# A change to a kernel

A Trainium2 kernel in raw Bass. Each change is traced through the code before it is run; then its result is given, and at the end why.

## The inputs

The reference program's inputs, by name, type and shape:

~~~text
L0_attn_x: float32 [2, 2048, 256]
L0_attn_W_attn: float32 [256, 768]
L0_attn_b_attn: float32 [768]
L0_attn_W_proj: float32 [256, 256]
L0_attn_b_proj: float32 [256]
L0_attn_omega: float32 [16, 128]
L0_ffn_Wg: float32 [4, 256]
L0_ffn_bg: float32 [4]
L0_ffn_Wi: float32 [1024, 256]
L0_ffn_Wo: float32 [256, 1024]
L0_ffn_A: float32 [4, 4, 256]
L0_ffn_B: float32 [4, 1024, 4]
L0_c: float32 [2, 256]
L0_wmod: float32 [256, 1536]
~~~

## The kernel

This version passes the check below. Parts that the changes do not touch are left out, as marked.

~~~python
from contextlib import ExitStack
import concourse.bass as bass
from concourse import mybir
P = 128
B, SEQ, C = 2, 2048, 256
H, DH, M = 16, 16, 128
F, E, R = 1024, 4, 4
T = 512
NT = T // P
KT = C // P
FT = F // P
NB = B * SEQ // T
BLOCKS_PER_ROW = SEQ // T
PAIRS = H // 2
GROUP = 4
GROUPS = H // GROUP
VA = P // GROUP
PAIR_ROWS = 2 * DH
XROWS = 3 * PAIR_ROWS + 4
LORA = E * R
LROWS = 96
LOGIT_ROW = 96
EPS_LN = 1e-5
EPS_DEN = 1e-6 * M
Q_SCALE = DH ** -0.5
TILES = 6
RUN = TILES // 2
RING = 3
PAD = -3.0e38
AHEAD = {0: 1, 1: 1, 2: 2, 3: 1, 5: 1, 6: 1, 7: 1, 8: 1, 9: 2, 10: 1}
assert sum(AHEAD.values()) == 2 * TILES
HALF = PAIRS // 2
def qk_columns(j):
# ... lines 34 to 40 stand in the diff
F32 = mybir.dt.float32
F32R = mybir.dt.float32r
CONSTS = {"ident": P, "causal": P, "headsum": VA, "prio": E, "expert": 2}
class Signal:
    def __init__(self, sem, per):
        self.sem, self.per = sem, per
    def at(self, n, c):
# ... lines 48 to 55 stand in the diff
            return ctx.enter_context(nc.sbuf_tensor(name, shape, dt))
        def sig(name, per=0):
            return Signal(ctx.enter_context(nc.semaphore(name)), per)
        const = sb("const", [P, sum(CONSTS.values())])
# ... lines 60 to 63 left out
        ident, causal, headsum, prio, expert = (cols[name] for name in CONSTS)
        wa_r, wa_l = sb("wa_r", [P, KT, 3 * C], F32R), sb("wa_l", [P, KT, 3 * C], F32R)
        wi_r, wi_l = sb("wi_r", [P, KT, F], F32R), sb("wi_l", [P, KT, F], F32R)
        wo_r, wo_l = sb("wo_r", [P, FT, C], F32R), sb("wo_l", [P, FT, C], F32R)
        wp_ga = sb("wp_ga", [P, B, KT, C])
        low_t = sb("low_t", [P, KT, P])
        lora_w, lora_d = sb("lora_w", [LROWS, F], F32R), sb("lora_d", [LROWS, F], F32R)
        omega_x = sb("omega_x", [XROWS, 2 * M], F32R)
        qk_bias = sb("qk_bias", [P, 4])
# ... lines 73 to 81 left out
        cT, sT = sb("cT", [P, KT, B]), sb("sT", [P, KT, B])
# ... lines 83 to 89 left out
        norm_r, norm_l = sb("norm_r", [P, T], F32R), sb("norm_l", [P, T], F32R)
        xq = sb("xq", [XROWS, 2, HALF, 2, T], F32R)
        v_ones = sb("v_ones", [P, NT, H, VA])
        phq = sb("phq", [P, 2, GROUP, T])
        phkT = sb("phkT", [P, 2, 2, T])
        am_phk = sb("am_phk", [P, 3, GROUP, T])
        am = am_phk[:, 0]
        prod_sb = sb("prod_sb", [P, NT, 2, P])
        s_sb = sb("s_sb", [P, NT, P])
        oT_sb = s_sb
        state = sb("state", [P, 2, GROUPS, P])
        den, rden = sb("den", [P, NT, GROUP]), sb("rden", [P, NT, GROUP])
# ... lines 102 to 108 stand in the diff
        wsum, w1 = sb("wsum", [P, NT]), sb("w1", [P, NT])
        pair_q = [phq[:, i // 2, 2 * (i % 2):2 * (i % 2) + 2] for i in range(4)]
# ... lines 111 to 113 left out
        g, rho = phq[:, 1], am[:, 3]
        yT = phkT[:, 0]
        y = tg[:].rearrange("p b (t c) -> p (b t) c", t=2)
        g_r, g_l = qk_r[:, 0:3], qk_l[:, 0:3]
        r2, lg = am[:, 0:2], am[:, 2]
        low = am_phk[0:LROWS, 2, 0]
        h_f = am_phk[:, 1, 0:2]
        flat = lambda ap: ap.rearrange("p a t -> p (a t)")
        wmod_raw = [[flat(phq[:, 0])[:, 2 * k * C:2 * (k + 1) * C] for k in range(KT)],
# ... lines 123 to 136 stand in the diff
        ring = [bank(f"ring{i}") for i in range(4)]
        pa = [bank("pa0"), bank("pa1")]
        prod = ctx.enter_context(nc.psum_tensor("prod", [P, NT, 2, P], F32))
        pb = [prod[:, 2 * b:2 * b + 2].rearrange("p c k m -> p (c k m)") for b in range(2)]
        turn = ring[RING][:].rearrange("p (c m) -> p c m", c=NT)
# ... lines 142 to 151 stand in the diff
        ld_cond, ld_x, ld_const = sig("ld_cond"), [sig("ld_x0"), sig("ld_x1")], sig("ld_const")
# ... lines 153 to 166 stand in the diff
        hT_ps, hT_r, hT_parts = sig("hT_ps", 2), sig("hT_r", 4), sig("hT_parts", 2)
        qk_ps, sq_ready = sig("qk_ps", 4), sig("sq_ready", 4)
        qk_split = sig("qk_split", 4)
# ... lines 170 to 174 left out
        v_ps, v_done = sig("v_ps", 2), sig("v_done", 2)
        proj_ps, exp_done = sig("proj_ps", PAIRS * TILES), sig("exp_done", PAIRS * TILES)
# ... lines 177 to 193 left out
        z1_ps, r1_done, z2_ps = sig("z1_ps", FT), sig("r1_done", FT), sig("z2_ps", FT)
        r2_done, g_sum, g_high, g_low = (sig(name, FT) for name in ("r2_done", "g_sum", "g_high", "g_low"))
        wo_mm, wo_first, fin = sig("wo_mm", FT), sig("wo_first", 1), sig("fin", 2)
# ... lines 197 to 199 left out
        out_rows = out.rearrange("b (n t p) c -> (b n) p t c", p=P, t=NT)
        def block_rows(rows, n):
            return rows[n] if isinstance(n, int) else rows[bass.ds(n, 1)].rearrange("o p t c -> p (o t) c")
        def over_tiles(row, k):
            return row.rearrange("p (o w) -> p o w", o=1).broadcast_to([P, k, row.shape[1]])
        def lora_cols(tile, half):
            return tile.rearrange("r (p h t) -> r h t p", h=2, t=LORA_TILES)[:, half]
        def last_bc(ap, k):
            return ap.broadcast_to([ap.shape[0], ap.shape[1], k])
        block = ctx.enter_context(nc.Block())
        @block.sync
        def _(sp):
            def load(signal, *pairs):
# ... lines 213 to 240 stand in the diff
            sp.sem_inc(scaled.sem, scaled.per)
            def send(n, j):
                wait(sp, qk_split, n, j + 1)
                for part, src in enumerate((qk_r, qk_l)):
                    sp.dma_start(parts_out[part, j // 2, :, j % 2], src[:, j, :].bitcast(F32)).then_inc(qk_out[j // 2].sem, 16)
            def send_norms(n, half):
                for part, src in enumerate((norm_r, norm_l)):
                    for kind in range(2):
                        row = (2 * half + kind) * VA
                        sp.dma_start(norms_out[half, part, :, :, kind].rearrange("a i t -> (a i) t"),
                                     src[row:row + 2 * GROUP, :].bitcast(F32)).then_inc(norm_out[half].sem, 16)
            def fetch_qk(n, half, pairs, signal):
                wait(sp, qk_out[half], n, qk_out[half].per)
# ... lines 254 to 257 left out
            def fetch_norms(n, half, pairs, signal):
                wait(sp, norm_out[half], n, norm_out[half].per)
# ... lines 260 to 263 left out
            def first_front():
                send(0, 0)
                send(0, 1)
                wait(sp, norm_split, 0, 1)
# ... lines 268 to 272 left out
                wait(sp, norm_split, 0, 2)
# ... lines 274 to 278 left out
            def next_front(n):
# ... lines 280 to 284 left out
                wait(sp, norm_split, n, 2)
# ... lines 286 to 290 left out
            def load_xr(n):
                wait(sp, read_ps, n, GROUPS - 1)
                sp.dma_start(xr[:], block_rows(x_rows, n)).then_inc(xr_loaded.sem, 16)
            def ffn_stores(n):
                dst = block_rows(out_rows, n)
                for b in range(2):
                    wait(sp, fin, n, b + 1)
                    sp.dma_start(dst[:, 2 * b:2 * b + 2, :],
                                 tg[:, b, :].rearrange("p (t c) -> p t c", t=2)).then_inc(out_done.sem, 16)
            first_front()
            sp.wait_ge(wp_done.sem, B)
            sp.sem_inc(tok_free.sem, 1)
            with sp.Fori(0, NB - 1) as i:
                wait(sp, tok_free, i, 1)
                sp.dma_start(tok[:], block_rows(x_rows, i + 1)).then_inc(x_loaded.sem, 16)
# ... lines 306 to 310 left out
            wait(sp, out_done, NB, out_done.per)
        @block.tensor
        def _(pe):
# ... lines 314 to 317 left out
            def setup_mods(step):
                pe.wait_ge(ld_mod[step].sem, 16 * KT)
# ... lines 320 to 329 left out
                mm.then_inc(mods_ps.sem, 1)
            def setup_gate(q):
# ... lines 332 to 336 left out
                mm.then_inc(gates_ps.sem, 1)
            def transpose1(n, after=None):
                for ready in hn_ready:
                    wait(pe, ready, n, ready.per)
                for k in range(KT):
                    if after is not None:
                        wait(pe, exp_done, after, PAIRS * TILES - RING + k + 1)
# ... lines 344 to 367 left out
            def values(n, halves=range(2)):
                for t in (2 * b + c for b in halves for c in range(2)):
                    dst = pb[t // 2][:, t % 2 * C:(t % 2 + 1) * C]
                    tt = slice(t * P, (t + 1) * P)
                    for k in range(KT):
                        mm = split3(dst, h_r[:, k, tt], h_l[:, k, tt],
# ... lines 374 to 408 stand in the diff
                        wait(pe, moved[0], n, moved[0].per)
# ... lines 410 to 418 stand in the diff
                        wait(pe, exp_done, n, tile - RING + 1)
                    if k < 4:
                        mm = pe.matmul(dst[:], omega_x[:, k // 2 * M:(k // 2 + 1) * M], xq[:, p // HALF, p % HALF, k % 2, :],
                                       start=True, stop=True)
                    else:
                        for c in range(2):
                            t = (2 * (k - 4) + c) * P
                            mm = pe.matmul(dst[:, c * 2 * M:(c + 1) * 2 * M], xq[:, p // HALF, p % HALF, 1, t:t + P], omega_x[:],
                                           start=True, stop=True)
                    mm.then_inc(proj_ps.sem, 1)
            def scores(n, q, a):
                if q:
                    wait(pe, exp_done, n, q * TILES + 2 * a + 2)
                if q == 0:
                    wait(pe, exp_done, n, 2 * TILES)
# ... lines 434 to 442 left out
            def products(n, gr):
                if gr == 0:
                    wait(pe, v_done, n, 2)
                wait(pe, am_done, n, GROUP * (gr + 1))
                wait(pe, exp_done, n, 2 * TILES * (gr + 1))
# ... lines 448 to 462 left out
            def state_reads(n, gr):
                wait(pe, s_step, n, (NT + 1) * (gr + 1))
                for c in range(NT):
                    for j in range(GROUP):
                        rows = slice(j * VA, (j + 1) * VA)
                        mm = pe.matmul(turn[rows, c, :], s_sb[:, c, rows], query(2 * gr + j // 2)[:, j % 2, c * P:(c + 1) * P],
                                       start=True, stop=True)
                mm.then_inc(read_ps.sem, 1)
            def out_transpose(n, gr):
                wait(pe, oT_added, n, gr + 1)
                for c in range(NT):
                    mm = pe.transpose(turn[:, c, :], oT_sb[:, c, :], ident)
                mm.then_inc(o_ps.sem, 1)
            def attend(n, front_next):
# ... lines 477 to 483 stand in the diff
                features(n, 2, second)
                scores(n, 1, 1)
                features(n, 3, first)
                products(n, 0)
                features(n, 3, second)
# ... lines 489 to 491 left out
                features(n, 4, first)
                scores(n, 3, 0)
                features(n, 4, second)
# ... lines 495 to 533 left out
            def projection(n, front_next):
                if front_next:
                    wait(pe, qk_split, n + 1, 2)
# ... lines 537 to 556 left out
            def ffn_head(n, front_next):
                if front_next:
                    wait(pe, qk_split, n + 1, 4)
# ... lines 560 to 581 left out
                rows = slice(LOGIT_ROW, LOGIT_ROW + E)
# ... lines 583 to 603 left out
            def experts(n, front_next):
                tile = 0
                if front_next:
                    wait(pe, v_done, n + 1, 2)
# ... lines 608 to 653 left out
            pe.wait_ge(ld_mod[1].sem, 16 * KT)
            setup_gate(0)
            norms(0, 1)
# ... lines 657 to 687 stand in the diff
                    qk(n + 1, 3, [0])
                y_transpose(n, 1)
                projection(n, front_next)
                if front_next:
                    qk(n + 1, 3, [1])
                    values(n + 1)
# ... lines 694 to 698 left out
            attend(NB - 1, False)
            after_attend(NB - 1, False)
# ... lines 701 to 707 stand in the diff
                qk = slice(0, 2 * C)
                for k in range(KT):
                    act.activation(wa_r[:, k, qk], wa_raw[k][:, qk], ACT.Copy, scale=Q_SCALE).then_inc(wa_high.sem, 1)
            def setup_values():
                v = slice(2 * C, 3 * C)
                for k in range(KT):
                    act.activation(wa_r[:, k, v], wa_raw[k][:, v], ACT.Copy).then_inc(wa_high.sem, 1)
            def setup_bias():
                act.wait_ge(ld_qkb.sem, 16)
                act.activation(qk_bias[:], qk_bias[:], ACT.Copy, scale=Q_SCALE).then_inc(set_act.sem, 1)
            def setup_gate(q):
                act.wait_ge(gates_ps.sem, q + 1)
                act.activation((ga_rows, gb_rows)[q], pb[q].rearrange("p (b c) -> p b c", b=B),
                               ACT.Copy).then_inc(gates_sb.sem, 1)
# ... lines 722 to 726 left out
            def front_hT(n):
                wait(act, mod1_set, n, 1)
                for k in range(KT):
                    wait(act, hT_ps, n, k + 1)
                    for dst in (h_f, h_r):
                        act.activation(dst[:, k, :], ring[k][:], ACT.Identity, bias=mod1_now[:, KT + k:KT + k + 1],
                                       scale=mod1_now[:, k:k + 1]).then_inc(hT_r.sem, 1)
            def front_qk(n, j):
                wait(act, qk_ps, n, j + 1)
                col = j % 2 * 2 + j // 2
                act.activation(qk_r[:, j, :], qk_bank[j][:], ACT.Identity, bias=qk_bias[:, col:col + 1])
                act.activation(qk_sq[:, j, :], qk_bank[j][:], ACT.Square,
                               bias=qk_bias[:, col:col + 1]).then_inc(sq_ready.sem, 1)
            def front_norm(n, half):
                wait(act, norm_mm, n, half + 1)
                rows = slice(2 * half * VA, 2 * (half + 1) * VA)
                act.activation(norm_r[rows], norm_bank[half][rows], ACT.Copy).then_inc(norm_full.sem, 1)
# ... lines 744 to 764 stand in the diff
                        c = 2 * (k - 4) * P
                        dst = am_phk[:, 1 + slot, 2 * (q % 2):2 * (q % 2) + 2, c:c + 2 * P]\
                            .rearrange("p a (c m) -> p c a m", c=2)
                        src = bank_of[:].rearrange("p (c a m) -> p c a m", c=2, a=2)
                    else:
                        dst = (query(q)[:, k // 2, :], phkT[:, q % 2, k // 2, :])[k % 2]
                        src = bank_of[:]
                    act.activation(dst, src, ACT.Exp).then_inc(exp_done.sem, 1)
            def attend(n, front_next):
                def copy(gr):
                    wait(act, prod_ps, n, 2 * gr + 1)
                    if gr:
                        wait(act, oT_added, n, gr)
                    act.activation(prod_sb[:, 0:2].rearrange("p c k m -> p (c k m)"), pb[0],
                                   ACT.Copy).then_inc(copied[0].sem, 1)
# ... lines 780 to 783 left out
                act.wait_ge(wp_done.sem, B)
# ... lines 785 to 797 left out
            def y_copy(n):
                for k in range(KT):
                    wait(act, yT_ps, n, k + 1)
                    act.activation(yT[:, k, :], y_bank[k], ACT.Copy).then_inc(yT_done.sem, 1)
            def ffn(n, front_next):
# ... lines 803 to 813 left out
                for k in range(KT):
                    wait(act, h2_full[k], n, 1)
                    act.activation(h_r[:, k, :], h_f[:, k, :], ACT.Copy).then_inc(h2_r.sem, 1)
# ... lines 817 to 819 left out
                act.activation(lg, ring[2][:], ACT.Copy).then_inc(lg_done.sem, 1)
                act.activation(low.bitcast(F32R), ring[2][0:LROWS, :], ACT.Copy).then_inc(low_high.sem, 1)
# ... lines 822 to 824 left out
                for f in range(FT + 3):
# ... lines 826 to 830 left out
                    if f == 0:
                        wait(act, rho_ps, n, 1)
                        act.activation(rho, pa[1][:], ACT.Copy).then_inc(rho_done.sem, 1)
                    if front_next and f > 0:
                        for _ in range(AHEAD.get(f, 0) + (AHEAD[0] if f == 1 else 0)):
                            features(n + 1, tile // TILES, [tile % TILES])
                            tile += 1
                    if 1 <= f <= FT:
# ... lines 839 to 845 left out
                        act.activation(g_r[:, k % 3, :], g[:, k % 4, :], ACT.Copy).then_inc(g_high.sem, 1)
            setup()
# ... lines 848 to 853 stand in the diff
            front_norm(0, 0)
            front_qk(0, 3)
# ... lines 856 to 869 stand in the diff
                    front_qk(n + 1, 1)
                    front_qk(n + 1, 2)
# ... lines 872 to 881 left out
        def _(dve):
# ... lines 883 to 888 left out
                return step
            def setup_constants():
# ... lines 891 to 897 stand in the diff
                dve.wait_ge(set_act.sem, 1)
                step(dve.tensor_scalar(ex[:, 0, 0:KT * B], s_col, 1.0, None, ALU.add))
                step(dve.reciprocal(exo[:, 0, 0:KT * B], ex[:, 0, 0:KT * B]))
                step(dve.tensor_tensor(s_col, c_col, exo[:, 0, 0:KT * B], ALU.mult))
# ... lines 902 to 904 left out
            def setup_mods(step):
                dve.wait_ge(mods_ps.sem, step + 1)
                mods = (pa[0], ring[0])[step][:, 0:8 * B].rearrange("p (m b) -> p b m", b=B)[:, :, 4 * step:4 * step + 4]
                dst = (mod1, mod2)[step][:, :, (0, 2 * C)[step]:]
                mod_step(dve.tensor_scalar(dst[:, :, 0:KT], mods[:, :, 0:KT], 1.0, None, ALU.add))
                mod_step(dve.tensor_copy(dst[:, :, KT:2 * KT], mods[:, :, KT:2 * KT]))
                if step == 0:
# ... lines 912 to 918 stand in the diff
                                  ALU.subtract).then_inc(om_done.sem, 1)
            def setup_wa(cols):
                for k in range(KT):
                    dve.wait_ge(wa_high.sem, (k if cols == 0 else KT + k) + 1)
                    w = slice(0, 2 * C) if cols == 0 else slice(2 * C, 3 * C)
                    if cols == 0:
                        dve.scalar_tensor_tensor(wa_l[:, k, w], wa_raw[k][:, w], Q_SCALE, wa_r[:, k, w].bitcast(F32),
                                                 ALU.mult, ALU.subtract).then_inc(wa_low.sem, 1)
                    else:
                        dve.tensor_tensor(wa_l[:, k, w], wa_raw[k][:, w], wa_r[:, k, w].bitcast(F32),
                                          ALU.subtract).then_inc(wa_low.sem, 1)
# ... lines 930 to 940 left out
            def normalize_apply(n, src, pool, ready):
                wait(dve, pool, n, 1)
                for t in range(NT // 2):
                    dve.tensor_scalar(tok[:, t, :], src[:, t, :], mv[:, t, 0:1], rstd[:, t:t + 1],
                                      ALU.subtract, ALU.mult).then_inc(ready.sem, 1)
# ... lines 946 to 962 left out
            def split_h(n, rounded, per, parts, ks=range(KT)):
                for k in ks:
                    wait(dve, rounded, n, per * (k + 1))
                    dve.tensor_tensor(h_l[:, k, :], h_f[:, k, :], h_r[:, k, :].bitcast(F32),
                                      ALU.subtract).then_inc(parts.sem, 1)
            def split_qk(n, j):
                wait(dve, sq_ready, n, j + 1)
                col = j % 2 * 2 + j // 2
                dve.scalar_tensor_tensor(qk_l[:, j, :], qk_bank[j][:], qk_bias[:, col:col + 1],
                                         qk_r[:, j, :].bitcast(F32), ALU.add, ALU.subtract).then_inc(qk_split.sem, 1)
            def split_norm(n, half):
                wait(dve, norm_full, n, half + 1)
                rows = slice(2 * half * VA, 2 * (half + 1) * VA)
                dve.tensor_tensor(norm_l[rows], norm_bank[half][rows], norm_r[rows].bitcast(F32),
                                  ALU.subtract).then_inc(norm_split.sem, 1)
            def split_norms(n):
                wait(dve, norm_full, n, 2)
                dve.tensor_tensor(norm_l[:], norm_bank[1][:], norm_r[:].bitcast(F32),
                                  ALU.subtract).then_inc(norm_split.sem, 2)
            def values(n, halves=range(2)):
                for b in halves:
                    wait(dve, v_ps, n, b + 1)
                    dve.tensor_tensor(v_ones[:, 2 * b:2 * b + 2, :, 0:DH],
# ... lines 986 to 1008 stand in the diff
                dve.tensor_tensor(am[:, 2 * (q % 2) + a, :].rearrange("p (c t) -> p c t", c=NT),
                                  score_bank(q, a)[:].rearrange("p (c t) -> p c t", c=NT),
                                  over_tiles(causal, NT), ALU.min).then_inc(am_done.sem, 1)
            def advance_state(n, gr):
# ... lines 1013 to 1017 left out
                dve.tensor_copy(s_sb[:, 0, :], start).then_inc(s_step.sem, 1)
                for c in range(NT):
                    wait(dve, s_step, n, c0 + c + 1)
                    after = s_sb[:, c + 1, :] if c + 1 < NT else state[:, 1, gr, :]
                    dve.tensor_tensor(after, s_sb[:, c, :], turn[:, c, :], ALU.add).then_inc(s_step.sem, 1)
            def add_reads(n, gr):
                wait(dve, read_ps, n, gr + 1)
                dve.tensor_tensor(oT_sb[:], prod_sb[:, :, 0, :], turn, ALU.add).then_inc(oT_added.sem, 1)
            def divide(n, gr):
# ... lines 1027 to 1030 left out
                dve.tensor_scalar(den[:], o[:, :, :, DH], EPS_DEN, None, ALU.add).then_inc(y_step.sem, 1)
# ... lines 1032 to 1038 left out
            def attend(n, front_next):
                def copy(gr):
                    wait(dve, prod_ps, n, 2 * gr + 2)
                    if gr:
                        wait(dve, oT_added, n, gr)
                    dve.tensor_copy(prod_sb[:, 2:4].rearrange("p c k m -> p (c k m)"), pb[1])\
                        .then_inc(copied[1].sem, 1)
# ... lines 1046 to 1086 left out
            def residual(n):
                wait(dve, xr_biased, n, 1)
                for b in range(2):
                    wait(dve, prj_ps, n, b + 1)
                    two = xr[:, 2 * b:2 * b + 2, :].rearrange("p t c -> p (t c)")
                    dve.tensor_tensor(two, pa[b][:], two, ALU.add).then_inc(x2_step.sem, 1)
# ... lines 1093 to 1103 left out
            def normalize_third(n):
                wait(dve, ln2_pool, n, 3)
                dve.tensor_scalar(tok[:, 2, :], xr[:, 2, :], mv[:, 2, 0:1], rstd[:, 2:3],
                                  ALU.subtract, ALU.mult).then_inc(h2n_vec.sem, 1)
# ... lines 1108 to 1149 left out
            def ratio(n):
# ... lines 1151 to 1153 left out
                dve.tensor_reduce(wsum[:], exo[:, :, 0:E], AX.X, ALU.add).then_inc(rt.sem, 1)
            def mask_low(n, front_next):
# ... lines 1156 to 1160 left out
                dve.tensor_tensor(low_both, low, pa[1][0:LROWS], ALU.mult).then_inc(low_masked.sem, 1)
            def experts(n):
                wait(dve, rho_done, n, 1)
                for f in range(FT + 1):
# ... lines 1165 to 1168 left out
                    if f >= 1:
                        k = f - 1
                        wait(dve, g_high, n, k + 1)
                        dve.tensor_tensor(g_l[:, k % 3, :], g[:, k % 4, :], g_r[:, k % 3, :].bitcast(F32),
                                          ALU.subtract).then_inc(g_low.sem, 1)
# ... lines 1174 to 1177 left out
            def finish(n):
                for b in range(2):
                    if b == 0:
                        wait(dve, wo_first, n, 1)
                    else:
                        wait(dve, wo_mm, n, FT)
# ... lines 1184 to 1191 left out
            def ffn_rest(n, front_next):
# ... lines 1193 to 1195 left out
                dve.tensor_tensor(low[64:96, :].bitcast(F32R), lg[64:96], low[64:96, :], ALU.subtract).then_inc(low_split.sem, 1)
# ... lines 1197 to 1206 left out
            normalize_apply(0, tok, ln1_pool, hn_ready[0])
            setup_mods(0)
# ... lines 1209 to 1214 stand in the diff
            split_qk(0, 2)
# ... lines 1216 to 1232 stand in the diff
                if front_next:
                    split_qk(n + 1, 2)
# ... lines 1235 to 1239 left out
                if front_next:
                    values(n + 1, [0])
                split_h(n, h2_r, 1, h2_parts)
                if front_next:
                    values(n + 1, [1])
# ... lines 1245 to 1248 left out
                after_attend(i, True)
            attend(NB - 1, False)
# ... lines 1251 to 1267 stand in the diff
                pool.tensor_scalar(lora_w[:], lora_w[:].bitcast(F32), expert[0:LROWS, 0:1], None,
                                   ALU.mult).then_inc(lora_parts.sem, 1)
            def gate(q, rows):
                pool.wait_ge(gates_sb.sem, q + 1)
                pool.tensor_scalar(half_sign, rows, 0.0, 0.5, ALU.is_ge, ALU.subtract).then_inc(set_gate.sem, 1)
                pool.wait_ge(set_gate.sem, 4 * q + 1)
                pool.tensor_tensor(rows, rows, half_sign, ALU.mult).then_inc(set_gate.sem, 1)
                pool.wait_ge(set_gate.sem, 4 * q + 2)
                pool.tensor_scalar(rows, rows, 0.125, 4.0, ALU.max, ALU.mult).then_inc(set_gate.sem, 1)
                pool.wait_ge(set_gate.sem, 4 * q + 3)
                pool.tensor_tensor(rows, rows, half_sign, ALU.mult).then_inc(set_gate.sem, 1)
# ... lines 1279 to 1309 left out
            def residual(n):
                wait(pool, xr_loaded, n, 16)
                wait(pool, mod2_set, n, 1)
# ... lines 1313 to 1322 stand in the diff
            gate_projection()
            lora_by_expert()
# ... lines 1325 to 1333 left out
def constants():
    import numpy as np
    r = np.arange(P)
    ident = np.eye(P, dtype=np.float32)
    causal = np.where(r[:, None] <= r[None, :], np.finfo(np.float32).max, 0).astype(np.float32)
    headsum = np.zeros((P, VA), np.float32)
    for p in range(P):
        h = p // DH
        headsum[p, h % 2 * GROUP + h // 2] = 1
# ... lines 1343 to 1362 stand in the diff
        arrays[f"in_{name}"] = a
        args.append(nc.dram_tensor(f"in_{name}", a.shape, mybir.dt.from_np(a.dtype), kind="ExternalInput").ap())
    out = nc.dram_tensor("out_x", (B, SEQ, C), F32, kind="ExternalOutput").ap()
    parts_out = nc.dram_tensor("qk_parts", (2, 2, P, 2, T), F32, kind="Internal").ap()
    norms_out = nc.dram_tensor("norm_parts", (2, 2, 2, HALF, 2, T), F32, kind="Internal").ap()
    build(nc, *args, out, parts_out, norms_out)
    r = run_bass_kernel_spmd(nc, [arrays], core_ids=[0])
    return r.results[0]["out_x"]
~~~

## The check

Each version is built for the chip and then run in the instruction-level simulator with its race detector on. The run must end, and the outputs must be finite and agree with the reference within bounds. A version can fail by a data race, a semaphore race, a deadlock, NaN or inf, wrong values, a read of memory that it has not written, or a refusal by the build. The simulator fills memory that was never written with NaN and refuses most reads of bytes that still belong to an earlier tile. The race detector takes semaphore waits and drains, with what follows from them, as order. Queue order serves between TensorE's matmuls and transposes, except in the row-tile case below; on another engine it does not order a compute instruction's write after an earlier compute instruction's read, whatever the distance. It also counts as data races, when nothing orders them, two engines on one PSUM bank and 32-partition quadrant, reads included; two matmuls from different row tiles of one tiling mode into one bank and quadrant; and two Pool instructions in which different Q7 cores both read or both write the same 16 partitions, the cores being counted from each operand's start partition. A wait on an engine's compute instruction covers its earlier compute instructions. Most reads of SBUF or PSUM bytes last written under another tensor's name are refused, padding included.

## Change 1, to the kernel above

~~~diff
--- before.py
+++ after.py
@@ -34,7 +34,7 @@
     kind, half = j % 2, j // 2
     return slice(kind * C + half * P, kind * C + (half + 1) * P)
 LORA_TILES = FT // 2
-LORA_DONE = 10
+LATE = 5
 ALU = mybir.AluOpType
 ACT = mybir.ActivationFunctionType
 AX = mybir.AxisListType
@@ -48,8 +48,8 @@
         return n * self.per + c
 def wait(eng, signal, n, c):
     eng.wait_ge(signal.sem, signal.at(n, c))
-def build(nc, x, w_attn, b_attn, w_proj, b_proj, omega, wg, bg, wi, wo, lora_a, lora_b, cond, wmod,
-          consts, norm_rows, out, parts_out, norms_out):
+def build(nc, x, w_attn, b_attn, b_columns, w_proj, b_proj, omega_rows, bg, wi_t, wo_t, low_cols, lora_rows, c_cols, wmod,
+          consts, out, parts_out, norms_out):
     ctx = ExitStack()
     with ctx:
         def sb(name, shape, dt=F32):
@@ -102,7 +102,6 @@
         tg = sb("tg", [P, 2, 2 * C])
         low_both = norm_r[0:LROWS]
         mk = sb("mk", [P, NT, LROWS])
-        lora_stage = [mk[:], s_sb[:, :, 0:LROWS]]
         route = sb("route", [P, 8, NT, E])
         rmax = sb("rmax", [P, 4, NT])
         ex, exo = sb("ex", [P, NT, E + 1]), sb("exo", [P, NT, E + 1])
@@ -123,14 +122,13 @@
                     [flat(phq[:, 1])[:, 4 * k * C:4 * (k + 1) * C] for k in range(KT)]]
         wa_raw = [flat(phkT[:, k])[:, 0:3 * C] for k in range(KT)]
         wi_raw = [flat(am_phk[:, 2, 2 * k:2 * k + 2]) for k in range(2)]
-        wo_raw = [flat(am[:, 2 * k:2 * k + 2]) for k in range(KT)]
-        low_raw = tg[:, 1, 0:C]
+        wo_raw = [flat(am[:, 2 * h:2 * h + 2]) for h in range(2)]
         om_f = am_phk[0:XROWS, 1, 3, 0:2 * M]
         bp_row = tg[:, 1, C:2 * C]
         half_sign = tok[:, 0:B]
         ga_rows, wp = xr[:, 0:B], xr[:, B:B + KT]
         gb_rows = mod2[:, :, 0:C]
-        lora_raw = prod_sb[:, 0, 0, :].rearrange("p (e t r) -> p t e r", t=FT, e=E)
+        lora_raw = prod_sb[0:LROWS].rearrange("p c k m -> p (c k m)")
         s_rep = tg[:].rearrange("p b n -> p (b n)")[:, 0:KT * B * P].rearrange("p (k b m) -> p k b m", k=KT, b=B)
         def bank(name):
             return ctx.enter_context(nc.psum_tensor(name, [P, 512], F32))
@@ -142,10 +140,7 @@
         qk_bank = [pa[0], pa[1], ring[2], ring[1]]
         y_bank = [ring[0][:], pb[0]]
         norm_bank = [ring[RING], ring[0]]
-        lead_bank = [ring[RING], pa[0], pa[1]]
-        wi_bank = [pa[0], pa[1], ring[2], ring[1]]
-        wo_bank = [ring[1], ring[2], ring[0], ring[2]]
-        low_bank, lora_bank = ring[1], [ring[0], ring[1]]
+        lead_bank = [ring[RING], pa[0], pa[1], ring[1], ring[2]]
         z_bank = [ring[3], ring[1], ring[0], ring[2]]
         score_bank = lambda q, a: (pa if q else pb)[a]
         proj_bank = lambda tile: pb[tile % 2] if tile < 2 * TILES else ring[tile % RING]
@@ -153,14 +148,14 @@
         ld_mod = [sig("ld_mod0"), sig("ld_mod1")]
         ld_wa, ld_qkb, ld_vb, ld_om, ld_wi, ld_wo = (sig("ld_" + x) for x in ("wa", "qkb", "vb", "om", "wi", "wo"))
         ld_lora, ld_wp, ld_low = sig("ld_lora"), sig("ld_wp"), sig("ld_low")
-        om_zero, om_high, om_done = sig("om_zero"), sig("om_high"), sig("om_done")
+        om_high, om_done = sig("om_high"), sig("om_done")
         set_const, set_silu, set_mod = (sig("set_" + x) for x in ("const", "silu", "mod"))
         wa_high, wa_low = sig("wa_high"), sig("wa_low")
         gates_sb, set_gate = sig("gates_sb"), sig("set_gate")
-        set_act, mods_ps, gates_ps, set_pool = sig("set_act"), sig("mods_ps"), sig("gates_ps"), sig("set_pool")
+        set_act, mods_ps, gates_ps = sig("set_act"), sig("mods_ps"), sig("gates_ps")
         wp_done = sig("wp_done")
         bias_gated = sig("bias_gated")
-        late_pe, late_vec, late_act = sig("late_pe"), sig("late_vec"), sig("late_act")
+        late_vec, late_act = sig("late_vec"), sig("late_act")
         wo_high = sig("wo_high")
         x_loaded, tok_free = sig("x_loaded", 16), sig("tok_free", 1)
         ln1_vec, ln1_pool, hn_ready = sig("ln1_vec", 10), sig("ln1_pool", 2), [sig("hn_vec", 2), sig("hn_act", 2)]
@@ -213,28 +208,20 @@
                 for dst, src in pairs:
                     sp.dma_start(dst, src, allow_slow_non_contiguous=True).then_inc(signal.sem, 16)
             row_bc = lambda ap, w: ap.rearrange("(o c) -> o c", o=1).broadcast_to([P, w])
-            load(ld_cond, *((cT[:, k, :], cond[:, k * P:(k + 1) * P].rearrange("b p -> p b")) for k in range(KT)))
+            load(ld_cond, (cT[:].rearrange("p k b -> p (k b)"), c_cols))
             w_rows = lambda w, k, cols: w[k * P:(k + 1) * P, cols]
             for b in range(2):
                 load(ld_x[b], (tok[:, 2 * b:2 * b + 2, :], x_rows[0, :, 2 * b:2 * b + 2, :]))
-            load(ld_mod[0], *((wmod_raw[0][k], w_rows(wmod, k, slice(0, 2 * C))) for k in range(KT)))
             load(ld_const, (const[:], consts))
-            load(ld_wa, *((wa_raw[k], w_rows(w_attn, k, slice(0, 3 * C))) for k in range(KT)))
-            load(ld_qkb, (qk_bias[:], b_attn[0:2 * C].rearrange("(j p) -> p j", p=P)))
+            load(ld_qkb, (qk_bias[:], b_columns))
             load(ld_mod[1], *((wmod_raw[1][k], w_rows(wmod, k, slice(2 * C, 6 * C))) for k in range(KT)))
-            sp.wait_ge(om_zero.sem, 1)
-            load(ld_om, *((om_f[k * PAIR_ROWS + a * DH:k * PAIR_ROWS + (a + 1) * DH, a * M:(a + 1) * M], omega)
-                          for a in range(2) for k in range(3)))
-            load(ld_om, (om_f[3 * PAIR_ROWS:XROWS, :], norm_rows))
-            load(ld_wi, *((wi_raw[k].rearrange("p (t d) -> p t d", t=FT // 2),
-                           wi.rearrange("(k t p) d -> k p t d", k=2, p=P)[k]) for k in range(2)))
+            load(ld_om, (om_f, omega_rows))
+            load(ld_wi, *((wi_raw[k], wi_t[k * P:(k + 1) * P, :]) for k in range(KT)))
             load(ld_vb, (v_bias[:], row_bc(b_attn[2 * C:3 * C], C)))
-            load(ld_wo, *((wo_raw[k], w_rows(wo, k, slice(0, F))) for k in range(KT)))
-            load(ld_lora, (lora_raw.rearrange("p t e r -> p e t r"), lora_b.rearrange("e (p t) r -> p e t r", p=P)))
-            sp.wait_ge(set_pool.sem, 1)
-            a_rows = lora_a.rearrange("e r d -> (e r) d")
-            load(ld_low, *((low_raw[q * LORA:(q + 1) * LORA, :], a_rows) for q in range(6)),
-                 (low_raw[LOGIT_ROW:LOGIT_ROW + E, :], wg))
+            load(ld_wo, *((wo_raw[h].rearrange("p (t c) -> p t c", c=C),
+                           wo_t[h * 4 * P:(h + 1) * 4 * P, :].rearrange("(t p) c -> p t c", p=P)) for h in range(2)))
+            load(ld_lora, (lora_raw, lora_rows))
+            load(ld_low, (low_t[:].rearrange("p k m -> p (k m)"), low_cols))
             load(ld_wp, (bp_row, row_bc(b_proj, C)), (wp, w_proj.rearrange("(k p) n -> p k n", p=P)),
                  (bg_row[:], row_bc(bg, E)))
             sp.sem_inc(out_done.sem, out_done.per)
@@ -374,35 +361,10 @@
                                     wa_r[:, k, 2 * C:3 * C], wa_l[:, k, 2 * C:3 * C], k == 0, k == KT - 1)
                     if t % 2:
                         mm.then_inc(v_ps.sem, 1)
-            def setup_wi(q):
-                wait(pe, qk_split, 0, q + 1)
-                k, half = q // 2, q % 2
-                for t in range(4):
-                    mm = pe.transpose(wi_bank[q][:, t * P:(t + 1) * P],
-                                      wi_raw[half][:, t * C + k * P:t * C + (k + 1) * P], ident)
-                mm.then_inc(late_pe.sem, 1)
-            def setup_low():
-                pe.wait_ge(ld_low.sem, 16 * 7)
-                for k in range(KT):
-                    mm = pe.transpose(low_bank[:, k * P:(k + 1) * P], low_raw[:, k * P:(k + 1) * P], ident)
-                mm.then_inc(late_pe.sem, 1)
-            def setup_lora(half):
-                if half == 0:
-                    pe.wait_ge(set_pool.sem, 13)
-                for t in range(LORA_TILES):
-                    mm = pe.transpose(lora_bank[half][0:LROWS, t * P:(t + 1) * P], lora_stage[half][:, t, :], ident)
-                mm.then_inc(late_pe.sem, 1)
-            def setup_wo(q):
-                for t in range(2):
-                    for k in range(KT):
-                        f = (2 * q + t) * P
-                        mm = pe.transpose(wo_bank[q][:, (t * KT + k) * P:(t * KT + k + 1) * P],
-                                          wo_raw[k][:, f:f + P], ident)
-                mm.then_inc(late_pe.sem, 1)
             def features(n, p, tiles=range(TILES), lead=False):
                 for k in tiles:
                     tile = p * TILES + k
-                    dst = lead_bank[tile % 3] if lead else proj_bank(tile)
+                    dst = lead_bank[tile % 5] if lead else proj_bank(tile)
                     if tile == 0 and lead:
                         pe.wait_ge(lead_moved.sem, 4 * 16)
                     if tile == 0 and not lead:
@@ -410,9 +372,9 @@
                     if tile == PAIRS // 2 * TILES:
                         wait(pe, moved[1], n, moved[1].per)
                     if tile == 0 and lead:
-                        pe.wait_ge(late_vec.sem, 2)
-                    if lead and tile >= 3:
-                        wait(pe, exp_done, n, tile - 2)
+                        wait(pe, qk_split, n, 4)
+                    if lead and tile >= 5:
+                        wait(pe, exp_done, n, tile - 4)
                     if not lead and 2 <= tile < 2 * TILES:
                         wait(pe, exp_done, n, tile - 1)
                     if tile >= 2 * TILES + RING:
@@ -477,7 +439,7 @@
                 first, second = range(RUN), range(RUN, TILES)
                 scores(n, 0, 0)
                 scores(n, 0, 1)
-                pe.wait_ge(late_vec.sem, 10)
+                pe.wait_ge(late_vec.sem, LATE)
                 pe.wait_ge(moved[0].sem, moved[0].per)
                 features(n, 2, first)
                 scores(n, 1, 0)
@@ -657,31 +619,14 @@
             setup_gate(1)
             wait(pe, norm_split, 0, 2)
             setup_mods(1)
-            pe.wait_ge(ld_wi.sem, 16 * 2)
-            for q in range(4):
-                setup_wi(q)
             pe.wait_ge(gates_sb.sem, 1)
             values(0, [0])
-            features(0, 0, range(RUN), lead=True)
-            pe.wait_ge(ld_wo.sem, 16 * KT)
-            pe.wait_ge(late_vec.sem, 4)
-            setup_wo(0)
-            features(0, 0, range(RUN, TILES), lead=True)
             pe.wait_ge(gates_sb.sem, 2)
             values(0, [1])
-            setup_wo(1)
-            features(0, 1, range(RUN), lead=True)
+            features(0, 0, lead=True)
+            features(0, 1, lead=True)
             pe.wait_ge(set_mod.sem, 4)
-            setup_wo(2)
-            pe.wait_ge(late_vec.sem, 5)
-            setup_low()
-            features(0, 1, range(RUN, TILES), lead=True)
-            pe.wait_ge(late_vec.sem, 6)
-            setup_wo(3)
-            pe.wait_ge(late_vec.sem, 7)
-            setup_lora(0)
-            pe.wait_ge(late_act.sem, 5)
-            setup_lora(1)
+            pe.wait_ge(ld_low.sem, 16)
             def after_attend(n, front_next):
                 y_transpose(n, 0)
                 if front_next:
@@ -701,7 +646,11 @@
         @block.scalar
         def _(act):
             def setup():
-                act.wait_ge(ld_cond.sem, 16 * KT)
+                for k in range(KT):
+                    act.dma_start(wmod_raw[0][k], wmod[k * P:(k + 1) * P, 0:2 * C]).then_inc(ld_mod[0].sem, 16)
+                for k in range(KT):
+                    act.dma_start(wa_raw[k], w_attn[k * P:(k + 1) * P, :]).then_inc(ld_wa.sem, 16)
+                act.wait_ge(ld_cond.sem, 16)
                 act.activation(sT[:], cT[:], ACT.Exp, scale=-1.0).then_inc(set_act.sem, 1)
                 normalize_rest(0)
                 act.wait_ge(ld_wa.sem, 16 * KT)
@@ -744,21 +693,17 @@
             def front_norms(n):
                 wait(act, norm_mm, n, 2)
                 act.activation(norm_r[:], norm_bank[1][:], ACT.Copy).then_inc(norm_full.sem, 2)
-            def setup_wi(q):
-                act.wait_ge(late_pe.sem, q + 1)
-                act.activation(wi_r[:, q // 2, q % 2 * T:(q % 2 + 1) * T], wi_bank[q][:], ACT.Copy).then_inc(late_act.sem, 1)
-            def setup_low():
-                act.wait_ge(late_pe.sem, 8)
-                act.activation(low_t[:].rearrange("p k m -> p (k m)"), low_bank[:, 0:KT * P],
-                               ACT.Copy).then_inc(late_act.sem, 1)
-            def setup_lora(half):
-                act.wait_ge(late_pe.sem, 10 + half)
-                act.activation(lora_cols(lora_w[:], half), lora_bank[half][0:LROWS, :].rearrange("r (t p) -> r t p", p=P),
-                               ACT.Copy).then_inc(late_act.sem, 1)
+            def setup_wi():
+                act.wait_ge(ld_wi.sem, 16 * KT)
+                for k in range(KT):
+                    act.activation(wi_r[:, k, :], wi_raw[k], ACT.Copy).then_inc(late_act.sem, 1)
+            def setup_lora():
+                act.wait_ge(ld_lora.sem, 16)
+                act.activation(lora_w[:], lora_raw, ACT.Copy).then_inc(late_act.sem, 1)
             def features(n, q, tiles, lead=False):
                 for k in tiles:
                     tile = q * TILES + k
-                    bank_of = lead_bank[tile % 3] if lead else proj_bank(tile)
+                    bank_of = lead_bank[tile % 5] if lead else proj_bank(tile)
                     wait(act, proj_ps, n, tile + 1)
                     slot = q // 2 % 2
                     if k >= 4:
@@ -848,6 +793,7 @@
             front_hT(0)
             setup_bias()
             setup_values()
+            setup_wi()
             act.wait_ge(set_act.sem, 2)
             for j in range(3):
                 front_qk(0, j)
@@ -856,14 +802,9 @@
             setup_gate(0)
             front_norm(0, 1)
             setup_gate(1)
-            for q in range(4):
-                setup_wi(q)
+            setup_lora()
             features(0, 0, range(TILES), lead=True)
-            features(0, 1, range(RUN), lead=True)
-            setup_low()
-            features(0, 1, range(RUN, TILES), lead=True)
-            setup_lora(0)
-            setup_lora(1)
+            features(0, 1, range(TILES), lead=True)
             def after_attend(n, front_next):
                 if front_next:
                     front_qk(n + 1, 0)
@@ -891,7 +832,6 @@
                 for tile, value in ((neg_half[:], -0.5), (state[:], 0.0),
                                     (v_ones[:, :, :, DH:VA], 1.0)):
                     dve.memset(tile, value).then_inc(set_const.sem, 1)
-                dve.memset(om_f, 0.0).then_inc(om_zero.sem, 1)
             def setup_silu():
                 step = chain(set_silu)
                 c_col, s_col = (ap[:].rearrange("p k b -> p (k b)") for ap in (cT, sT))
@@ -912,7 +852,7 @@
                     dve.tensor_copy(mod1_now[:], mod1[:, 0, :]).then_inc(mod1_set.sem, 1)
             def setup_omega():
                 low = slice(PAIR_ROWS, 2 * PAIR_ROWS)
-                dve.wait_ge(ld_om.sem, 16 * 7)
+                dve.wait_ge(ld_om.sem, 16)
                 dve.tensor_copy(omega_x[:], om_f).then_inc(om_high.sem, 1)
                 dve.wait_ge(om_high.sem, 1)
                 dve.tensor_tensor(omega_x[low, :], om_f[low, :], omega_x[low, :].bitcast(F32),
@@ -986,23 +926,22 @@
                                       pb[b].rearrange("p (t h d) -> p t h d", t=2, d=DH),
                                       over_tiles(v_bias[:], 2).rearrange("p t (h d) -> p t h d", d=DH),
                                       ALU.add).then_inc(v_done.sem, 1)
-            def setup_wi(q):
-                dve.wait_ge(late_act.sem, q + 1)
-                w = slice(q % 2 * T, (q % 2 + 1) * T)
-                dve.tensor_tensor(wi_l[:, q // 2, w], wi_bank[q][:], wi_r[:, q // 2, w].bitcast(F32),
-                                  ALU.subtract).then_inc(late_vec.sem, 1)
-            def setup_lora(half):
-                dve.wait_ge(late_act.sem, 6 + half)
-                dve.tensor_tensor(lora_cols(lora_w[32:64], half),
-                                  lora_bank[half][32:64, :].rearrange("r (t p) -> r t p", p=P),
-                                  lora_cols(lora_w[32:64].bitcast(F32), half), ALU.subtract).then_inc(late_vec.sem, 1)
-            def setup_wo(q):
-                dve.wait_ge(late_pe.sem, (5, 6, 7, 9)[q])
-                two = slice(2 * q, 2 * q + 2)
-                high = wo_r[:, two, :].rearrange("p t c -> p (t c)")
-                dve.tensor_copy(high, wo_bank[q][:]).then_inc(wo_high.sem, 1)
-                dve.wait_ge(wo_high.sem, q + 1)
-                dve.tensor_tensor(wo_l[:, two, :].rearrange("p t c -> p (t c)"), wo_bank[q][:],
+            def setup_wi():
+                for k in range(KT):
+                    dve.wait_ge(late_act.sem, k + 1)
+                    dve.tensor_tensor(wi_l[:, k, :], wi_raw[k], wi_r[:, k, :].bitcast(F32), ALU.subtract)\
+                       .then_inc(late_vec.sem, 1)
+            def setup_lora():
+                dve.wait_ge(late_act.sem, KT + 1)
+                dve.tensor_tensor(lora_w[32:64], lora_raw[32:64], lora_w[32:64].bitcast(F32), ALU.subtract)\
+                   .then_inc(late_vec.sem, 1)
+            def setup_wo(h):
+                dve.wait_ge(ld_wo.sem, 16 * 2)
+                four = slice(4 * h, 4 * h + 4)
+                high = wo_r[:, four, :].rearrange("p t c -> p (t c)")
+                dve.tensor_copy(high, wo_raw[h]).then_inc(wo_high.sem, 1)
+                dve.wait_ge(wo_high.sem, h + 1)
+                dve.tensor_tensor(wo_l[:, four, :].rearrange("p t c -> p (t c)"), wo_raw[h],
                                   high.bitcast(F32), ALU.subtract).then_inc(late_vec.sem, 1)
             def causal_scores(n, q, a):
                 wait(dve, a_ps, n, 2 * q + a + 1)
@@ -1209,6 +1148,7 @@
             setup_wa(0)
             split_h(0, hT_r, 2, hT_parts)
             setup_wa(1)
+            setup_wi()
             split_qk(0, 0)
             split_qk(0, 1)
             setup_omega()
@@ -1216,17 +1156,12 @@
             split_norm(0, 0)
             split_qk(0, 3)
             split_norm(0, 1)
+            setup_wo(0)
             setup_mods(1)
-            for q in range(4):
-                setup_wi(q)
             dve.wait_ge(ld_vb.sem, 16)
-            values(0, [0])
-            setup_wo(0)
-            values(0, [1])
-            for q in range(1, 4):
-                setup_wo(q)
-            setup_lora(0)
-            setup_lora(1)
+            values(0)
+            setup_wo(1)
+            setup_lora()
             dve.wait_ge(ld_wp.sem, 16 * 3)
             dve.wait_ge(bias_gated.sem, 1)
             def after_attend(n, front_next):
@@ -1251,17 +1186,8 @@
             after_attend(NB - 1, False)
         @block.gpsimd
         def _(pool):
-            def setup():
-                pool.memset(low_raw, 0.0).then_inc(set_pool.sem, 1)
-            def setup_lora():
-                pool.wait_ge(ld_lora.sem, 16)
-                for half, stage in enumerate(lora_stage):
-                    for q in range(6):
-                        pool.tensor_copy(stage[:, :, q * LORA:(q + 1) * LORA].rearrange("p t (e r) -> p t e r", r=R),
-                                         lora_raw[:, LORA_TILES * half:LORA_TILES * (half + 1)])\
-                            .then_inc(set_pool.sem, 1)
             def lora_by_expert():
-                pool.wait_ge(late_vec.sem, LORA_DONE)
+                pool.wait_ge(late_vec.sem, LATE)
                 pool.tensor_scalar(lora_d[:], lora_w[:].bitcast(F32), expert[0:LROWS, 1:2], None,
                                    ALU.mult).then_inc(lora_parts.sem, 1)
                 pool.wait_ge(lora_parts.sem, 1)
@@ -1313,10 +1239,8 @@
                 wait(pool, y_step, n, 3 * GROUPS)
                 two = xr[:]
                 pool.tensor_tensor(two, two, over_tiles(bpg_now, NT), ALU.add).then_inc(xr_biased.sem, 1)
-            setup()
             pool.wait_ge(set_const.sem, 1)
             rstd_of(0, ln1_vec, ln1_pool)
-            setup_lora()
             gate(0, ga_rows)
             gate_bias()
             gate(1, gb_rows)
@@ -1343,20 +1267,40 @@
     prio = np.broadcast_to(np.arange(E, 0, -1, dtype=np.float32), (P, E))
     expert = np.stack([r % 32 < LORA, r % 32 >= LORA], 1).astype(np.float32)
     consts = np.concatenate([ident, causal, headsum, prio, expert], 1)
-    rows = np.zeros((4, 2 * M), np.float32)
+    rows = np.zeros((XROWS, 2 * M), np.float32)
     for part in range(2):
         for a in range(2):
-            rows[2 * part + a, a * M:(a + 1) * M] = -0.5
-    return {"consts": np.ascontiguousarray(consts), "norm_rows": rows}
-_INS = ['L0_attn_x', 'L0_attn_W_attn', 'L0_attn_b_attn', 'L0_attn_W_proj', 'L0_attn_b_proj', 'L0_attn_omega',
-        'L0_ffn_Wg', 'L0_ffn_bg', 'L0_ffn_Wi', 'L0_ffn_Wo', 'L0_ffn_A', 'L0_ffn_B', 'L0_c', 'L0_wmod',
-        'consts', 'norm_rows']
+            rows[3 * PAIR_ROWS + 2 * part + a, a * M:(a + 1) * M] = -0.5
+    return {"consts": np.ascontiguousarray(consts), "norm_rows_padded": rows}
+def laid_out(inputs):
+    import numpy as np
+    rows = {name: np.asarray(inputs[name]) for name in inputs}
+    low = np.zeros((P, C), np.float32)
+    low[0:6 * LORA] = np.tile(rows['L0_ffn_A'].reshape(LORA, C), (6, 1))
+    low[LOGIT_ROW:LOGIT_ROW + E] = rows['L0_ffn_Wg']
+    omega = rows['norm_rows_padded'].copy()
+    for k in range(3):
+        for a in range(2):
+            omega[k * PAIR_ROWS + a * DH:k * PAIR_ROWS + (a + 1) * DH, a * M:(a + 1) * M] = rows['L0_attn_omega']
+    return {
+        'wi_columns': rows['L0_ffn_Wi'].T,
+        'wo_columns': rows['L0_ffn_Wo'].T,
+        'low_columns': low.T.reshape(KT, P, P).transpose(1, 0, 2).reshape(P, KT * P),
+        'lora_rows': np.tile(rows['L0_ffn_B'].transpose(0, 2, 1).reshape(LORA, F), (6, 1)),
+        'omega_rows': omega,
+        'c_columns': rows['L0_c'].T.reshape(KT, P, B).transpose(1, 0, 2).reshape(P, KT * B),
+        'qk_bias_columns': rows['L0_attn_b_attn'][0:2 * C].reshape(4, P).T,
+    }
+_INS = ['L0_attn_x', 'L0_attn_W_attn', 'L0_attn_b_attn', 'qk_bias_columns', 'L0_attn_W_proj', 'L0_attn_b_proj',
+        'omega_rows', 'L0_ffn_bg', 'wi_columns', 'wo_columns', 'low_columns', 'lora_rows', 'c_columns', 'L0_wmod',
+        'consts']
 def kernel(**inputs):
     import numpy as np
     import concourse.bacc as bacc
     from concourse.bass_utils import run_bass_kernel_spmd
     nc = bacc.Bacc("TRN2", target_bir_lowering=False, num_devices=1)
     inputs = {**inputs, **constants()}
+    inputs = {**inputs, **laid_out(inputs)}
     arrays, args = {}, []
     for name in _INS:
         a = np.ascontiguousarray(inputs[name])
~~~

### Trace

**Step 1. The hunks in order.**
- `LORA_DONE = 10` becomes `LATE = 5`. The `build` arguments become host-laid-out arrays.
- `lora_stage` and `low_raw` go. `wo_raw` is two `[P, 1024]` halves of `am`. `lora_raw` is `prod_sb[0:LROWS]`, flat.
- `lead_bank` grows to `ring[3], pa0, pa1, ring[1], ring[2]`. The setup transpose banks go.
- `om_zero`, `set_pool` and `late_pe` go.
- SP: single loads for cond, qkb, om, lora and low. `ld_mod[0]` and `ld_wa` move to the ACT queue.
- PE: `setup_wi/low/lora/wo` go, with their waits. Lead features run five deep. `attend` waits `LATE`. The startup is shortened.
- ACT: `setup_wi`, `setup_lora`. DVE: `setup_wi`, `setup_wo(h)`, `setup_lora`, reordered. Pool: staging removed.
- Host: `laid_out`.

**Step 2. Host layouts.** `wi_columns` is `Wi.T`, [256, 1024]; `wi_raw[k]` takes rows k·128 onward, [128, 1024]. `wo_columns` is [1024, 256]; half h takes 512 rows as `(t p) c -> p t c`, [128, 4, 256], matching `wo_r[:, four, :]`. `low.T.reshape(KT, P, P).transpose(1, 0, 2)` puts `low[m, 128k+p]` at `[p, k, m]`, what the removed transposes produced. The old LoRA stage used f = 8p + t and `lora_cols` undid it, so natural order is the same; `prod_sb` holds 4·2·128 = 1024 columns. Omega is 3·32 + 4 = 100 rows by 256, zeros included. cond is `[p, (k b)]`, matching `cT`. All agree.

**Step 3. DMA counts.** `ld_cond` 16, `ld_om` 16, `ld_low` 16, `ld_lora` 16, `ld_wi` 32 and `ld_wo` 32 each equal the loads issued. `ld_mod[0]` and `ld_wa` still reach 32. Each wait takes the full total, which the Trainium skill (DMA: Bandwidth & Descriptors) requires before the data counts as landed.

**Step 4. Can the new order deadlock?** SP loses two waits and gains none. ACT runs `setup_values`, then `setup_wi` on `ld_wi`, then `front_qk`. DVE runs `setup_wa(1)`, then `setup_wi` on `late_act` 1 and 2, which ACT gives without needing DVE. `late_vec` goes 1, 2 (wi), 3 (wo 0), 4 (wo 1), 5 (lora), so `LATE = 5` is reached. `late_act` ends at KT+1 = 3, as `setup_lora` expects. No printed cycle exists.

**Step 5. Are the raw buffers overwritten too early?** `wi_raw` is `am_phk[:, 2]`, first overwritten by features of pair 2, after `late_vec >= 5`. `prod_sb` is overwritten after products, later still. `wo_raw[0]` is `am[:, 0:2]`, overwritten by `causal_scores` of q = 0, before the `LATE` wait in PE's order. DVE runs `setup_wo(0)` before `setup_mods(1)`, and PE's `pe.wait_ge(set_mod.sem, 4)` precedes `attend`, so the chain through `a_ps` holds. `wo_raw[1]` is overwritten for q = 1, after `LATE`. `om_f` shares `am_phk[:, 1, 3]` with pair 1; `setup_omega` precedes `split_qk(0, 2)`, and lead features wait `qk_split` 4. These are ordered.

**Step 6. The five lead banks.** Tile 5 reuses `ring[3]` from tile 0 and waits `exp_done >= 1`; tile 11 waits 7, covering tile 6. Earlier DVE readers of `pa`, `ring[1]`, `ring[2]` and `ring[3]` are `setup_mods(0)`, the qk splits and `split_norm(0, 0)`, none later than `split_qk(0, 3)`. That wait also covers ACT, since DVE waited `sq_ready` and `norm_full`. `ring[0]`, read by `setup_mods(1)`, is not a lead bank, and its later user follows `set_mod >= 4`. The deeper ring is sound.

**Step 7. Which orders went with the removed PE waits?** Formerly DVE ran `values(0, [0])`, `setup_wo(0)`, `values(0, [1])`, `setup_wo(1..3)`. PE waited `late_vec >= 5`, 6 and 7 before `attend`. The waits for 6 and 7 also proved that both DVE `values` reads of `pb[0]` and `pb[1]` were over. These waits are gone.

**Step 8. Who next writes `pb`?** `score_bank(q, a)` is `pb[a]` for q = 0, so `scores(0, 0, 0)` and `scores(0, 0, 1)` overwrite what DVE reads in:

`dve.tensor_tensor(v_ones[...], pb[b]..., over_tiles(v_bias[:], 2)..., ALU.add).then_inc(v_done.sem, 1)`

Is a PE wait after that read printed before the scores? The startup gives `gates_sb` 1 and 2 (ACT's reads of `pb`), `qk_split` 4, `lead_moved`, `exp_done`, `set_mod` 4 and `ld_low` 16. On DVE, `setup_mods(1)` comes before `dve.wait_ge(ld_vb.sem, 16)` and `values(0)`, so `set_mod` 4 says nothing about them.

**Step 9. Does `exp_done` carry the order indirectly?** `scores` for q = 0 waits `exp_done` 12. ACT's lead features wait on `proj_ps`; before them ACT waits on norms, gates and `ld_lora`. None follows DVE `values`. `lead_moved` comes from SP's fetches, which wait on norm and qk splits. No chain appears.

**Step 10. Later waits.** `pe.wait_ge(late_vec.sem, LATE)` would cover the reads but stands after both q = 0 scores. `products` waits `v_done` 2, later again. For blocks n ≥ 1, `experts` of block n-1 waits `v_done` of n, so only block 0 is exposed. Nine lines of `scores` are left out and might hold a wait; they cannot be assumed to. By the PSUM page of the Trainium skill, a TensorE write against a VectorE read of one bank and quadrant collides, so this pair needs a semaphore.

**Step 11. Remaining places.** Pool's `lora_by_expert` waits `late_vec` 5, the LoRA subtract itself. `low_t` is read after `ld_low`. The new operands are fp32 in SBUF, and the 32:64 rows share one quadrant. The removed stages in `mk` and `s_sb` fed only the old setup, and printed writers of `s_sb` fill it before `state_reads`.

**Step 12. Weighing.** Layouts, counts and the larger ring hold. The one open access is block 0's `scores` write into `pb` against DVE's `values(0)` read, whose cover was the deleted `late_vec` waits. On the printed lines nothing orders them, and a detector working from order would report this however early the reads usually finish. The forecast is a data race on `pb`, with the unseen lines of `scores` as the main doubt.

Verdict before the run: it fails with a data race (chance of passing: 40 in 100).

### Result

The version failed with a data race.

~~~text
PsumBankConflict: PSUM bank conflict (core 0): PE WRITE(prod) and the earlier DVE READ(prod) both use PSUM bank 6, partitions 0-31, and nothing orders them: the earlier instruction is DVE instruction #43 and engine PE is only synchronized with DVE instructions through #42.
Prior Instruction I-2551 : DVE TensorTensor wait:S[v_ps]>=1 out=[dt.float32@v_ones_set:[[2048, 128], [32, 32], [1, 16]]] in=[dt.float32@prod_set:[[1024, 128], [1, 512]], dt.float32@v_bias_set:[[256, 128], [0, 2], [1, 256]]] op=AluOpType.add  update:S[v_done]++1
Current Instruction I-350 :  PE Matmult wait:S[exp_done]>=R[PE_tmp_347] out=[dt.float32@prod_set:[[1024, 128], [1, 128]]] in=[dt.float32@phq_set:[[4096, 128], [1, 128]], dt.float32@phkT_set:[[2048, 128], [1, 128]]] start_tensor_calc=True stop_tensor_calc=True tile_size=(128, 128) tile_position=(0, 0) 
~~~

## Trying a fix

Steps 8 to 10 found this. DVE #43, which waits `v_ps` 1, is `values(0)` reading `pb[0]`, bank 6; PE I-350 is the first `scores` write, synchronized only through #42. Waiting for `v_done` 2 at startup also covers `pb[1]`.

~~~diff
--- before.py
+++ after.py
@@ -628,4 +628,5 @@
             pe.wait_ge(set_mod.sem, 4)
             pe.wait_ge(ld_low.sem, 16)
+            pe.wait_ge(v_done.sem, 2)
             def after_attend(n, front_next):
                 y_transpose(n, 0)
~~~

`v_done` reaches 2 only after both DVE reads of `pb`, and the wait stands before block 0's `scores`; later blocks have theirs in `experts`. It cannot deadlock on the printed lines: DVE `values(0)` needs `v_ps`, which PE has already given, `ld_vb`, and setup work that waits on nothing later in PE. The lead banks and raw buffers appear ordered, so the remaining risk is a second race in left-out lines. Chance of passing: 85 in 100.

The patched version passed the check.

The run confirms that a wait for `v_done` 2 before block 0's `attend` removes the reported conflict and that no second fault stood behind it; the patched version was not run on a chip. The patch cures the fault. It gives up overlap: both `values(0)` reads must now end before the first score write, where a wait for 1 ahead of `scores(0, 0, 0)` and for 2 ahead of `scores(0, 0, 1)` would be narrower.

## Why change 1 failed

The rule that decides is the check's PSUM bank rule: two engines on one bank and quadrant need an order between them. Before the change, DVE ran a `setup_wo` after each `values` half, so PE's `late_vec` waits for 5 and 6 covered both reads. The Trainium skill's PSUM page makes it real: overlapping accesses raise `PSUM_COLLISION`, and a colliding reader mostly gets wrong data. The result on a chip is harmed if the two meet, and also if the score write lands first, since it overwrites bytes of `pb[0]` that `values(0)` still has to read; how often either would happen was not measured.

The trace in hindsight. The forecast was right, and by the right cause. Step 8 decided it: `set_mod` 4 stops just short of `values(0)`. Step 7's account of the lost `late_vec` waits also holds. Step 4 says that ACT gives `late_act` 1 and 2 without needing DVE, which is too strong: `front_hT(0)` stands before ACT's `setup_wi` and waits `mod1_set`, which DVE raises. DVE does so in `setup_mods(0)`, before its own `setup_wi`, so there is still no cycle. Steps 9 and 10 rested partly on left-out lines, of `fetch_qk`, `fetch_norms` and `scores`; the result settles that these hold no wait that covers the read. The patched version keeps the layouts, counts and five-bank ring of steps 2 to 6, so the check accepts them.

To carry over. When setup work is deleted together with its semaphore waits, list which other reads and writes on the signalling engine those waits also covered, and check that each PSUM bank's next writer is still ordered after its last reader, by a wait of its own or through a chain of waits.
